# A change to a kernel

A Trainium2 kernel in raw Bass. Each change is traced through the code before it is run; then its result is given, and at the end why.

## The inputs

The reference program's inputs, by name, type and shape:

~~~text
x: float32 [32, 128, 128]
ctx_1024: float32 [32, 128, 128]
mask_BxS2_fk1: float32 [32, 128]
L0_xattn_Wq: float32 [128, 128]
L0_xattn_bq: float32 [128]
L0_xattn_Wk: float32 [128, 128]
L0_xattn_bk: float32 [128]
L0_xattn_Wv: float32 [128, 128]
L0_xattn_bv: float32 [128]
L0_xattn_Wo: float32 [128, 128]
L0_xattn_bo: float32 [128]
L0_ffn_gate_w: float32 [32, 128]
L0_ffn_w1: float32 [32, 128, 96]
L0_ffn_w3: float32 [32, 128, 96]
L0_ffn_w2: float32 [32, 96, 128]
L0_ffn_e_bias: float32 [32]
L1_xattn_Wq: float32 [128, 1024]
L1_xattn_Wk: float32 [128, 1024]
L1_xattn_Wv: float32 [128, 1024]
L1_xattn_Wo: float32 [1024, 128]
L1_ffn_gate_w: float32 [128, 8]
L1_ffn_w1: float32 [8, 128, 64]
L1_ffn_w3: float32 [8, 128, 64]
L1_ffn_w2: float32 [8, 64, 128]
L1_ffn_ws1: float32 [128, 128]
L1_ffn_ws3: float32 [128, 128]
L1_ffn_ws2: float32 [128, 128]
~~~

## The kernel

This version passes the check below. Parts that the changes do not touch are left out, as marked.

~~~python
import concourse.bass as bass
from concourse import mybir
from contextlib import ExitStack
import math
import numpy as np
F32 = mybir.dt.float32
F32R = mybir.dt.float32r
F16 = mybir.dt.float16
I32 = mybir.dt.int32
U32 = mybir.dt.uint32
ACT = mybir.ActivationFunctionType
ALU = mybir.AluOpType
AX = mybir.AxisListType
B, S, D = 32, 128, 128
P = 128
H = 16
D0, D1 = D // H, 64
GB = 4
G = B // GB
EPS = 1e-5
E0, I0, K0 = 32, 96, 4
E1, I1, K1, HS = 8, 64, 2, 128
# ... lines 23 to 25 left out
NONE = -1e30
# ... lines 27 to 34 left out
    g, at = divmod(s + FILL0, 8)
# ... lines 36 to 42 left out
def attention0(nc, mem, psum, x_all, ctx_all, const, w, dram, ctx_rows):
    NP = 2 * B
    FIRST, LAST = -FILL0, NP + 5
    scale = float(np.float32(1.0) / np.sqrt(np.float32(D0)))
    lifted = LN_LIFT / scale
    def sb(name, shape, dt=F32):
        return mem.enter_context(nc.sbuf_tensor(f"{name}_a0", shape, dt))
    def sem(name):
        return mem.enter_context(nc.semaphore(f"{name}_a0"))
    ident = const["ident"]
# ... lines 53 to 64 left out
    rden, att, att_t = sb("rden", [P, H]), sb("att", [P, D]), sb("att_t", [P, D])
# ... lines 66 to 75 left out
    s_rden, s_att, s_att_mm, s_att_t, s_out, s_x = (sem(n) for n in ("rden", "att", "att_mm", "att_t", "out", "x"))
# ... lines 77 to 417 left out
    for kind, lag in (("y", 13), ("l", 14), ("m", 17)):
# ... lines 419 to 421 left out
def places1(first, last):
    place, n = {}, 0
# ... lines 424 to 428 left out
    return place
def grading(nc, mem):
    def sb(name, shape, dt=F32):
        return mem.enter_context(nc.sbuf_tensor(f"{name}_c1", shape, dt))
    tiles = {"xhat2": sb("xhat2", [P, GB, D]), "stats2": sb("stats2", [P, GB, 6]), "meanvar2": sb("meanvar2", [P, GB, 2]),
# ... lines 434 to 443 stand in the diff
    scale = float(np.float32(1.0) / np.sqrt(np.float32(HD)))
    place = places1(FIRST, LAST)
    def sb(name, shape, dt=F32):
        return mem.enter_context(nc.sbuf_tensor(f"{name}_a1", shape, dt))
    def sem(name):
        return mem.enter_context(nc.semaphore(f"{name}_a1"))
    ident, sel, mask = const["ident"], w["sel"], const["mask"]
# ... lines 451 to 462 left out
    att, att_t = sb("att", [P, 2, 512]), sb("att_t", [P, 1024])
    T_BANK, M_BANK, PV = psum[:, 0:2, :], psum[:, 2:4, :], psum[:, 4:6, 0:4 * (HD + 1)]
    SHARED = [psum[:, 6 + n, :] for n in range(RING1)]
    s_set, s_stats, s_mv, s_var, s_rstd, s_xhat = (sem(n) for n in ("set", "stats", "mv", "var", "rstd", "xhat"))
    s_keys, s_vals = [sem(f"keys{n}") for n in range(2)], [sem(f"vals{n}") for n in range(2)]
    s_full, s_upper, s_free = ([sem(f"{n}{i}") for i in range(RING1)] for n in ("full", "upper", "free"))
    s_mm, s_max, s_sc, s_exp, s_pv = (sem(n) for n in ("max_mm", "max", "scores", "exp", "pv"))
    s_den, s_rden, s_att = sem("den"), sem("rden"), sem("att")
    s_fetch, s_add, s_whole = [sem(f"fetch{n}") for n in range(NF1)], sem("add"), sem("whole")
# ... lines 472 to 478 stand in the diff
        b, half = n
        return q[:, b // GB % 2, 4 * half:4 * half + 4, b % GB * P:(b % GB + 1) * P]
# ... lines 481 to 487 stand in the diff
                    sp.wait_ge(s_sc, 8 * (g - 2) + 8)
                for n in range(2):
                    for part, k_half in enumerate((k_a, k_b)):
                        sp.dma_start(k_half[:, g % 2, 4 * n:4 * n + 4, :], keys[g, n, :, part]).then_inc(s_keys[g % 2], 16)
                if g >= 2:
# ... lines 493 to 498 stand in the diff
                bank, n = place[item]
                pe.wait_ge(s_free[bank], n + 1)
            def scores(s):
                b, j = divmod(s, 2)
                tok, par = slice(b % GB * P, (b % GB + 1) * P), b // GB % 2
                await_free(("nmt", b))
                if s:
                    pe.wait_ge(s_exp, s)
                for i in range(4):
                    ch = 4 * j + i
                    for hi_q, hi_k in ((True, True), (False, True), (True, False)):
                        for part in range(2):
                            rows = slice(64 * part, 64 * part + 64)
# ... lines 512 to 514 left out
                    for part in range(2):
                        rows = slice(64 * part, 64 * part + 64)
# ... lines 517 to 519 left out
            def maxima(s):
# ... lines 521 to 527 left out
                for i in range(4):
                    for part in range(2):
                        rows = slice(64 * part, 64 * part + 64)
# ... lines 531 to 547 left out
            def shared(item):
                kind, n = item
                bank, count = place[item]
# ... lines 551 to 556 left out
                elif kind == "q":
                    await_free(("x", n[0]))
                    w_hi, w_lo = w["wq"]
                    for i in range(4):
                        cols, part = slice((4 * n[1] + i) * P, (4 * n[1] + i + 1) * P), o[:, i * P:(i + 1) * P]
# ... lines 562 to 568 left out
                elif kind == "l":
                    await_free(("y", n))
                    for t in range(GB):
                        tok = slice((n * GB + t) * P, (n * GB + t + 1) * P)
                        scored = o[:, t * E1:(t + 1) * E1]
                        nc.tensor.matmul(scored, y[0][:, tok], gate[0][:, :], start=True, stop=False)
                        nc.tensor.matmul(scored, y[0][:, tok], gate[1][:, :], start=False, stop=False)
                        last_ = nc.tensor.matmul(scored, y[1][:, tok], gate[0][:, :], start=False, stop=True)
# ... lines 577 to 584 stand in the diff
                elif kind == "att":
                    b, j = divmod(n, 2)
                    pe.wait_ge(s_att, n + 1)
                    for m in range(4):
                        last_ = nc.tensor.transpose(o[:, m * P:(m + 1) * P],
                                                    att[:, j, m * P:(m + 1) * P], ident[:])
                else:
                    await_free(("att", 2 * n))
                    await_free(("att", 2 * n + 1))
# ... lines 594 to 610 left out
        def _(act):
            def exponentials(s):
# ... lines 613 to 616 left out
                nc.scalar.activation(probs[:, s % 3, :], pair, ACT.Exp, scale=scale).then_inc(s_exp, 1)
            def shared(item):
                kind, n = item
                bank, count = place[item]
# ... lines 621 to 623 left out
                act.wait_ge(s_full[bank], count + 1)
                if kind == "x":
                    nc.scalar.activation(x_hi[:, :], o[:, 0:P], ACT.Copy).then_inc(s_upper[bank], 1)
                elif kind == "q":
                    if n[0] >= 2 * GB:
                        act.wait_ge(s_sc, 2 * (n[0] - 2 * GB) + 2)
                    nc.scalar.activation(queries(q_a, n), o.rearrange("p (c k) -> p c k", k=P), ACT.Copy).then_inc(s_upper[bank], 1)
                elif kind == "y":
                    nc.scalar.activation(y[0][:, n * 512:(n + 1) * 512], o, ACT.Copy).then_inc(s_upper[bank], 1)
                elif kind == "l":
                    if n:
                        act.wait_ge(s_comb, n)
                    nc.scalar.activation(expo[:, :, :], o[:, 0:GB * E1].rearrange("p (t e) -> p t e", e=E1), ACT.Exp,
# ... lines 637 to 646 stand in the diff
                    nc.scalar.activation(negmax_t[:, n % 2, :], o[:, 0:P], ACT.Copy).then_inc(s_free[bank], 1)
                else:
                    b, j = divmod(n, 2)
                    if j == 0 and b:
                        out_bank, out_n = place[("out", b - 1)]
                        act.wait_ge(s_full[out_bank], out_n + 1)
                    nc.scalar.activation(att_t[:, 512 * j:512 * j + 512], o, ACT.Copy).then_inc(s_free[bank], 1)
# ... lines 654 to 661 left out
        def _(dve):
# ... lines 663 to 668 left out
                    last_ = nc.vector.scalar_tensor_tensor(x_b, fetched[:, b % NF1, k, :], chosen["share"][:, b, k:k + 1], x_b,
                                                           ALU.mult, ALU.add)
                    last_.then_inc(s_add if k < K0 - 1 else s_whole, 1)
            def statistics(b):
                dve.wait_ge(s_whole, b + 1)
                nc.vector.bn_stats(stats[:, :], x_all[:, b * D:(b + 1) * D]).then_inc(s_stats, 1)
                dve.wait_ge(s_stats, b + 1)
                if b >= 2:
                    dve.wait_ge(s_xhat, b - 1)
                nc.vector.bn_aggr(meanvar[:, b % 2, :], stats[:, :]).then_inc(s_mv, 1)
            def shared(item):
# ... lines 680 to 686 stand in the diff
                    x_b = x_all[:, n * D:(n + 1) * D]
# ... lines 688 to 694 stand in the diff
                elif kind == "q":
                    last_ = nc.vector.tensor_tensor(queries(q_b, n), o.rearrange("p (c k) -> p c k", k=P), queries(q_a, n),
                                                    ALU.subtract)
# ... lines 698 to 705 stand in the diff
                dve.wait_ge(s_mm, s + 1)
                if j == 0 and b >= 2:
                    bank, n = place[("nmt", b - 2)]
# ... lines 709 to 712 left out
            def attention_out(s):
# ... lines 714 to 723 left out
                dst = att[:, j, :].rearrange("p (i n d) -> p n i d", n=2, d=HD)
# ... lines 725 to 727 left out
            def after(instruction):
                done[0] += 1
                instruction.then_inc(s_choice, 1)
                dve.wait_ge(s_choice, done[0])
# ... lines 732 to 743 left out
            def grade(g):
                bank, n = place[("l", g)]
                dve.wait_ge(s_free[bank], n + 1)
# ... lines 747 to 756 left out
            def share(g):
                after(nc.vector.scalar_tensor_tensor(earned[:, :, :], marked[:, :, 0:E1], 1.5 * NONE, biased[:, :, 0:E1],
                                                     ALU.is_lt, ALU.mult))
                after(nc.vector.tensor_reduce(total[:, :], earned[:, :, :], AX.X, ALU.add))
                after(nc.vector.reciprocal(total[:, :], total[:, :]))
# ... lines 762 to 779 stand in the diff
                    shared(item)
                if 0 <= s - 1 < NP:
                    attention_out(s - 1)
# ... lines 783 to 854 left out
                nc.tensor.transpose(bank[n][:, 0:rows], raw[name], const["ident"][0:rows, 0:rows]).then_inc(s_mm, 1)
# ... lines 856 to 878 left out
def experts0(nc, mem, psum, x_all, ctx_all, const, w, a, dram, chosen, later, kept, last):
    rows_x, rows_y = dram
    keys, vals = kept
    ident = const["ident"]
    def sb(name, shape, dt=F32):
        return mem.enter_context(nc.sbuf_tensor(f"{name}_x0", shape, dt))
    def sem(name):
        return mem.enter_context(nc.semaphore(f"{name}_x0"))
# ... lines 887 to 895 left out
    with ExitStack() as routing:
        def rt(name, shape, dt=F32):
            return routing.enter_context(nc.sbuf_tensor(f"{name}_r0", shape, dt))
        def rsem(name):
            return routing.enter_context(nc.semaphore(f"{name}_r0"))
# ... lines 901 to 906 left out
        half = rt("half", [P, 192], F16)
        ABOVE, UP_TO, BELOW = half[:, 0:128], half[0:E0, 128:160], half[0:E0, 160:192]
        ones16, zeros = rt("ones16", [P, P], F16), rt("zeros", [P, 2, 2 * D], F16)
# ... lines 910 to 913 left out
        rows = rt("rows", [P, 2, GB, 2, D], F16)
        turned = rt("turned", [P, 2, GB, 2, P], F16)
        score, biased = rt("score", [P, 2, GB, E0]), rt("biased", [P, GB, E0 + 4])
        top8, top, marked = rt("top8", [P, GB, 8]), rt("top", [P, GB, 8]), rt("marked", [P, GB, E0 + 4])
        mark = rt("mark", [P, 2, GB, E0], F16)
        earned, total, comb = rt("earned", [P, GB, E0]), rt("total", [P, GB]), rt("comb", [P, GB, E0])
# ... lines 920 to 936 left out
        CNT, ROW, PAD_COUNT = psum[:, 4, 0:128], psum[:, 4, 128:508], psum[:, 4, 508:509]
# ... lines 938 to 953 left out
        with nc.Block() as block:
# ... lines 955 to 1034 left out
                        nc.tensor.matmul(o, turned[:, g % 2, t, 0, :], w["gate"][0][:, :], start=True, stop=False)
                        nc.tensor.matmul(o, turned[:, g % 2, t, 0, :], w["gate"][1][:, :], start=False, stop=False)
                        last_ = nc.tensor.matmul(o, turned[:, g % 2, t, 1, :], w["gate"][0][:, :], start=False, stop=True)
# ... lines 1038 to 1154 left out
            def _(dve):
                done = [0]
                def after(instruction):
                    done[0] += 1
                    instruction.then_inc(s_c, 1)
                    dve.wait_ge(s_c, done[0])
# ... lines 1161 to 1230 left out
                    after(nc.vector.tensor_reduce(chosen["share"][:, g * GB:(g + 1) * GB, :], same[:, :, :, :], AX.X, ALU.add))
                def split(n, views):
                    src, hi, lo = views
# ... lines 1234 to 1286 left out
            def _(pool):
# ... lines 1288 to 1299 left out
                for g in range(G):
# ... lines 1301 to 1304 left out
                    for t in range(GB):
# ... lines 1306 to 1311 left out
                        for k in range(K0):
                            nc.gpsimd.indirect_dma_start(
                                rows_x, bass.IndirectOffsetOnAxis(ap=index[:, g * GB + t, k:k + 1], axis=0),
                                rows[:, g % 2, t, :, :].rearrange("p h d -> p (h d)"), None).then_inc(s_scatter[g % 2], 16)
    LAG = 2
    with ExitStack() as tiles:
        def tl(name, shape, dt=F32):
            return tiles.enter_context(nc.sbuf_tensor(f"{name}_t0", shape, dt))
        def tsem(name):
            return tiles.enter_context(nc.semaphore(f"{name}_t0"))
        listed = tl("listed", [P, 4, 2, 2, 2 * D], F16)
        turned = tl("turned", [P, 2, 2, 2, TILE], F16)
# ... lines 1324 to 1334 stand in the diff
        s_listed, s_store = [tsem(f"listed{n}") for n in range(4)], [tsem(f"store{n}") for n in range(2)]
        XT = [psum[:, n, :].bitcast(F16) for n in range(2)]
        GT, UP, Y = ([psum[:, n + m, :] for m in range(2)] for n in (2, 4, 6))
        with nc.Block() as block:
            @block.sync
            def _(sp):
# ... lines 1341 to 1356 left out
                for n, name in ((0, "1"), (1, "3")):
                    sp.dma_start(raw_last[:, n, 0:routed].rearrange("p (e i) -> p e i", i=I1),
                                 a["L1_ffn_w" + name].rearrange("e h i -> h e i")).then_inc(s_last, 16)
                    sp.dma_start(raw_last[:, n, routed:NF], a["L1_ffn_ws" + name]).then_inc(s_last, 16)
                sp.dma_start(raw_last[:, 2, 0:routed].rearrange("p (c d) -> p c d", d=D),
# ... lines 1362 to 1368 stand in the diff
                sp.wait_ge(s_store[1], 16 * (PAIRS // 2))
            @block.tensor
            def _(pe):
# ... lines 1372 to 1401 left out
                def down(q):
# ... lines 1403 to 1405 left out
                    for i in range(2):
                        hi = record_flat[0:I0, 4 * I0:][:, bass.ds(at[q, i], D)]
                        lo = record_flat[0:I0, 4 * I0 + D:][:, bass.ds(at[q, i], D)]
                        for j in range(2):
                            n = 2 * i + j
                            o, cols = Y[q % 2][:, n * D:(n + 1) * D], slice(n * P, (n + 1) * P)
# ... lines 1412 to 1426 left out
            def _(act):
                def finish(q):
# ... lines 1429 to 1431 left out
                    nc.scalar.activation(result[:, q % 2, :, :].rearrange("p i d -> p (i d)"), Y[q % 2][:, :],
                                         ACT.Copy).then_inc(s_result, 1)
# ... lines 1434 to 1436 left out
                for q in range(PAIRS + LAG + 1):
                    if q < PAIRS:
                        act.wait_ge(s_gate, q + 1)
                        if q >= 2:
                            act.wait_ge(s_hid, q - 1)
                        nc.scalar.activation(gate[:, q % 2, :], GT[q % 2][0:I0, :], ACT.Silu).then_inc(s_silu, 1)
# ... lines 1443 to 1449 stand in the diff
                        act.wait_ge(s_hid, q + 1)
                        if q >= 3:
                            act.wait_ge(s_down, q - 2)
                        nc.scalar.activation(h_hi[:, q % 3, :], hidden[:, q % 2, :], ACT.Copy).then_inc(s_hh, 1)
            @block.vector
            def _(dve):
# ... lines 1456 to 1474 left out
                        last_ = nc.vector.tensor_copy(chosen["row"][:, :, :], packed8[:, :, 0:K0])
                    last_.then_inc(s_packed, 1)
                copy(0)
                for q in range(PAIRS):
# ... lines 1479 to 1481 left out
                    dve.wait_ge(s_silu, q + 1)
                    if q >= 2:
                        dve.wait_ge(s_hl, q - 1)
                    nc.vector.tensor_tensor(hidden[:, q % 2, :], UP[q % 2][0:I0, :], gate[:, q % 2, :],
                                            ALU.mult).then_inc(s_hid, 1)
                    if q % 2 == 1 and 5 <= q < 5 + 2 * 7:
                        pack(q // 2 - 2)
                    if q % 4 == 0 and 12 <= q < 12 + 4 * len(lowers):
                        dve.wait_ge(s_last_hi, q // 4 - 2)
                        src, hi = uppers[q // 4 - 3]
                        nc.vector.tensor_tensor(lowers[q // 4 - 3], src, hi, ALU.subtract)
            @block.gpsimd
            def _(pool):
                for q in range(PAIRS):
# ... lines 1496 to 1498 left out
                    nc.gpsimd.tensor_tensor(h_lo[:, q % 3, :], hidden[:, q % 2, :], h_hi[:, q % 3, :],
                                            ALU.subtract).then_inc(s_hl, 1)
# ... lines 1501 to 1507 stand in the diff
        return mem.enter_context(nc.semaphore(f"{name}_f1"))
# ... lines 1509 to 1532 stand in the diff
            def up(n):
                g, k = units[n]
                a, cols = slice(k * P, (k + 1) * P), slice(g * 512, (g + 1) * 512)
                if n >= 2:
                    pe.wait_ge(s_silu, n - 1)
                for (hi, lo), dst, done in ((w["w1"], GATE[n % 2], s_g), (w["w3"], UP[n % 2], s_u)):
                    if done is s_u and n >= 2:
                        pe.wait_ge(s_hid, n - 1)
# ... lines 1541 to 1555 stand in the diff
                a = slice(k * P, (k + 1) * P)
                pe.wait_ge(s_wl, n + 1)
                if k == 0 and g >= 2:
                    pe.wait_ge(s_x, g - 1)
# ... lines 1560 to 1566 left out
                last_.then_inc(s_y, 1)
# ... lines 1568 to 1570 left out
                    last_ = nc.tensor.transpose(SPARE[:, t * P:(t + 1) * P], xhat2[:, t, :], const["ident"][:])
                last_.then_inc(s_full, 1)
            def logits_late():
                pe.wait_ge(s_free, 1)
                hi, lo = w["gate"]
                for t in range(GB):
                    tok = slice(((G - 1) * GB + t) * P, ((G - 1) * GB + t + 1) * P)
                    o = SPARE[:, t * E1:(t + 1) * E1]
                    nc.tensor.matmul(o, y[0][:, tok], hi[:, :], start=True, stop=False)
                    nc.tensor.matmul(o, y[0][:, tok], lo[:, :], start=False, stop=False)
                    last_ = nc.tensor.matmul(o, y[1][:, tok], hi[:, :], start=False, stop=True)
                last_.then_inc(s_full, 1)
# ... lines 1583 to 1590 stand in the diff
                    up(n)
                if n >= 2:
                    down(n - 2)
# ... lines 1594 to 1600 left out
        def _(act):
            def upper(n):
                g, k = units[n]
                if n >= WRING:
                    act.wait_ge(s_y, n - WRING + 1)
                if k < ROUTED:
                    act.wait_ge(s_a, shares(n) + 1)
                    src = weighted[:, n % 3, :]
                else:
                    act.wait_ge(s_hid, n + 1)
                    src = hidden[:, n % 3, :]
                nc.scalar.activation(w_hi[:, n % WRING, :], src, ACT.Copy).then_inc(s_wh, 1)
            for n in range(len(units)):
                act.wait_ge(s_g, n + 1)
                if n >= 2:
                    act.wait_ge(s_hid, n - 1)
                nc.scalar.activation(gate_act[:, n % 2, :], GATE[n % 2], ACT.Silu).then_inc(s_silu, 1)
                if n:
                    upper(n - 1)
                if n == 3:
                    act.wait_ge(s_full, 1)
                    nc.scalar.activation(y[0][:, LATE], SPARE, ACT.Copy).then_inc(s_upper, 1)
                if n == 5:
                    act.wait_ge(s_full, 2)
                    nc.scalar.activation(expo[:, :, :], SPARE[:, 0:GB * E1].rearrange("p (t e) -> p t e", e=E1), ACT.Exp,
# ... lines 1626 to 1633 stand in the diff
            def add(g):
                dve.wait_ge(s_y, CHUNKS * g + CHUNKS)
                rows = x_all[:, g * 512:(g + 1) * 512]
                nc.vector.tensor_tensor(rows, YB[g % 2], rows, ALU.add).then_inc(s_x, 1)
            done = [1 + 8 * (G - 1)]
            def after(instruction):
                done[0] += 1
                instruction.then_inc(s_choice, 1)
                dve.wait_ge(s_choice, done[0])
# ... lines 1643 to 1651 left out
            def grade_late():
                dve.wait_ge(s_free, 2)
# ... lines 1654 to 1660 left out
                for t in range(GB):
                    last_ = nc.vector.match_replace(marked[:, t, :], top[:, t, :], biased[:, t, :], 2.0 * NONE)
                after(last_)
            def share_late():
                after(nc.vector.scalar_tensor_tensor(earned[:, :, :], marked[:, :, 0:E1], 1.5 * NONE, biased[:, :, 0:E1],
# ... lines 1666 to 1674 stand in the diff
                dve.wait_ge(s_silu, n + 1)
                dve.wait_ge(s_u, n + 1)
                if n >= 3:
# ... lines 1678 to 1687 stand in the diff
                    dve.wait_ge(s_upper, 1)
                    nc.vector.tensor_tensor(y[1][:, LATE], SPARE, y[0][:, LATE], ALU.subtract).then_inc(s_free, 1)
                if n == 5:
# ... lines 1691 to 1699 stand in the diff
            def normal_late():
                pool.wait_ge(s_mv2, G)
                nc.gpsimd.tensor_tensor(vareps2[:, :], meanvar2[:, :, 1], const["eps"][:, :].broadcast_to([P, GB]),
# ... lines 1703 to 1713 left out
            for n, (g, k) in enumerate(units):
                pool.wait_ge(s_wh, n + 1)
                src = weighted if k < ROUTED else hidden
                nc.gpsimd.tensor_tensor(w_lo[:, n % WRING, :], src[:, n % 3, :], w_hi[:, n % WRING, :],
# ... lines 1718 to 1729 stand in the diff
        psum = mem.enter_context(nc.psum_tensor("psum", [P, 8, 512], F32))
        bank = [psum[:, i, :] for i in range(8)]
        x_all = sb("x_all", [P, B * D])
        ctx_all = sb("ctx_all", [P, B * D])
# ... lines 1734 to 1740 stand in the diff
        s_in, s_mk = (mem.enter_context(nc.semaphore(n)) for n in ("inputs", "mask_tr"))
        bo0 = sb("bo0", [P, D])
        const["s_power"] = mem.enter_context(nc.semaphore("power_set"))
        maskt = sb("mask_rows", [B, P])
        const["s_rest"] = mem.enter_context(nc.semaphore("inputs_rest"))
        s_raw = mem.enter_context(nc.semaphore("raw_in"))
# ... lines 1747 to 1751 left out
        with nc.Block() as block:
            @block.sync
            def _(sp):
                def rows(t, first, last):
                    return t[:, first * D:last * D].rearrange("p (b d) -> p b d", d=D)
                x_rows, ctx_rows = a["x"].rearrange("b s d -> s b d"), a["ctx_1024"].rearrange("b s d -> s b d")
                sp.dma_start(rows(x_all, 0, GB), x_rows[:, 0:GB, :]).then_inc(s_in, 16)
                for dst, src in ((const["ident"][:, :], a["c_ident"]), (raw0["wq"], a["L0_xattn_Wq"]),
                                 (raw0["wk"], a["L0_xattn_Wk"]), (raw0["wv"], a["L0_xattn_Wv"]),
                                 (raw0["wo"], a["L0_xattn_Wo"]), (raw0["gate"], a["L0_ffn_gate_w"]),
# ... lines 1762 to 1775 stand in the diff
                nc.vector.memset(const["eps"][:, :], EPS)
                nc.vector.memset(const["unit"][:, :], 1.0)
                nc.vector.memset(const["ones"][:, :], 0.0).then_inc(const["s_power"], 1)
# ... lines 1779 to 1784 left out
        with ExitStack() as scope:
            def sc(name, shape, dt=F32):
                return scope.enter_context(nc.sbuf_tensor(name, shape, dt))
            w = {n: (sc(f"{n}0_hi", [P, P], F32R), sc(f"{n}0_lo", [P, P], F32R)) for n in ("wq", "wk", "wv")}
            w |= {"wo": sc("wo0", [P, D]), "bias": bias0, "bo": bo0, "gate": gate0}
            layer0_weights(nc, scope, bank, const, w, raw0, s_raw)
            attention0(nc, scope, psum, x_all, ctx_all, const, w, spill, a["ctx_1024"].rearrange("b s d -> s b d"))
        first.close()
# ... lines 1793 to 1813 stand in the diff
    ident = np.eye(P, dtype=f)
    rows = np.arange(P)
# ... lines 1816 to 1826 stand in the diff
    route[0:E0, 128:160] = e[:, None] <= e[None, :]
    route[0:E0, 160:192] = TILE * (e[:, None] < e[None, :])
    route[:, 192:224] = e * STRIDE + 1
    route[:, 224:256] = TILE * e
    route[:, 256:256 + TILES] = np.arange(TILES)
    route[:, 256 + TILES:256 + 2 * TILES] = TILE * np.arange(TILES)
# ... lines 1833 to 1840 stand in the diff
    nc = bacc.Bacc("TRN2", target_bir_lowering=False, num_devices=1)
    arrays = {n: np.ascontiguousarray(v) for n, v in inputs.items()}
    arrays.update(constants())
    args = {n: nc.dram_tensor(n, v.shape, F32, kind="ExternalInput").ap() for n, v in arrays.items()}
    out = nc.dram_tensor("out", (B, S, D), F32, kind="ExternalOutput").ap()
    spill = (nc.dram_tensor("narrow_q", (2, P, 2, 512), F16, kind="Internal").ap(),
             nc.dram_tensor("narrow_k", (2, P, 2, 512), F16, kind="Internal").ap())
    kept = (nc.dram_tensor("keys1", (G, 2, P, 2, 4, 512), F16, kind="Internal").ap(),
# ... lines 1849 to 1854 stand in the diff
~~~

## The check

Each version is built for the chip and then run in the instruction-level simulator with its race detector on. The run must end, and the outputs must be finite and agree with the reference within bounds. A version can fail by a data race, a semaphore race, a deadlock, NaN or inf, wrong values, a read of memory that it has not written, or a refusal by the build. The simulator fills memory that was never written with NaN and refuses most reads of bytes that still belong to an earlier tile. The race detector takes semaphore waits and drains, with what follows from them, as order. Queue order serves between TensorE's matmuls and transposes, except in the row-tile case below; on another engine it does not order a compute instruction's write after an earlier compute instruction's read, whatever the distance. It also counts as data races, when nothing orders them, two engines on one PSUM bank and 32-partition quadrant, reads included; two matmuls from different row tiles of one tiling mode into one bank and quadrant; and two Pool instructions in which different Q7 cores both read or both write the same 16 partitions, the cores being counted from each operand's start partition. A wait on an engine's compute instruction covers its earlier compute instructions. Most reads of SBUF or PSUM bytes last written under another tensor's name are refused, padding included.

## Change 1, to the kernel above

~~~diff
--- before.py
+++ after.py
@@ -434,10 +434,10 @@
              "vareps2": sb("vareps2", [P, GB]), "rstd2": sb("rstd2", [P, GB]), "expo": sb("expo", [P, GB, E1]),
              "biased": sb("biased", [P, GB, E1 + 4]), "top8": sb("top8", [P, GB, 8]), "top": sb("top", [P, GB, 8]),
              "marked": sb("marked", [P, GB, E1 + 4]), "earned": sb("earned", [P, GB, E1]), "total": sb("total", [P, GB]),
-             "comb": sb("comb", [P, GB, 2, 16]), "comb_up": sb("comb_up", [32, 512], F16)}
+             "comb": sb("comb", [P, GB, E1]), "comb_rows": sb("comb_rows", [E1, 512])}
     names = ("stats2", "mv2", "rstd2", "xhat2", "choice", "comb")
     return tiles, [mem.enter_context(nc.semaphore(f"{n}_c1")) for n in names]
-def attention1(nc, mem, psum, x_all, const, w, rows_y, chosen, kept, gate, y, comb_t, graded):
+def attention1(nc, mem, psum, x_all, const, w, rows_y, chosen, kept, gate, y, spread, graded):
     NP = 2 * B
     FIRST, LAST = -10, NP + 3
     HD = D1
@@ -472,7 +472,8 @@
     tiles, (s_stats2, s_mv2, s_rstd2, s_xhat2, s_choice, s_comb) = graded
     xhat2, stats2, meanvar2, vareps2, rstd2 = (tiles[n] for n in ("xhat2", "stats2", "meanvar2", "vareps2", "rstd2"))
     expo, biased, top8, top, marked = (tiles[n] for n in ("expo", "biased", "top8", "top", "marked"))
-    earned, total, comb, comb_up = (tiles[n] for n in ("earned", "total", "comb", "comb_up"))
+    earned, total, comb, comb_rows = (tiles[n] for n in ("earned", "total", "comb", "comb_rows"))
+    share_rows, first_share, s_kept, s_first = spread
     def lane(part, i):
         return slice(part * 512 + i * P, part * 512 + (i + 1) * P)
     def queries(q, n):
@@ -481,7 +482,7 @@
     with nc.Block() as block:
         @block.sync
         def _(sp):
-            for g in range(G):
+            def load_keys_values(g):
                 if g == 1:
                     sp.wait_ge(s_mm, 1)
                 if g >= 2:
@@ -493,6 +494,23 @@
                     sp.wait_ge(s_pv, 8 * (g - 2) + 8)
                 for n in range(2):
                     sp.dma_start(v_x[:, g % 2, 2 * n:2 * n + 2, :, :], vals[g, n]).then_inc(s_vals[g % 2], 16)
+            def keep_shares(g):
+                bank, n = place[("m", g)]
+                sp.wait_ge(s_free[bank], n + 1)
+                if g:
+                    sp.wait_ge(s_kept, 16 * g)
+                sp.dma_start(share_rows[g], comb_rows[:, :]).then_inc(s_kept, 16)
+            for g in range(G + 3):
+                if g < G:
+                    load_keys_values(g)
+                if 0 <= g - 3 < G - 1:
+                    keep_shares(g - 3)
+                if g == 4:
+                    sp.wait_ge(s_kept, 16)
+                    for half in range(2):
+                        sp.dma_start(*share_parts(share_rows, first_share, 0, half)).then_inc(s_first, 16)
+            sp.wait_ge(s_kept, 16 * (G - 1))
+            sp.wait_ge(s_first, 32)
         @block.tensor
         def _(pe):
             def await_free(item):
@@ -577,8 +595,7 @@
                 elif kind == "m":
                     pe.wait_ge(s_comb, n + 1)
                     for t in range(GB):
-                        last_ = nc.tensor.transpose(o[0:32, t * P:(t + 1) * P],
-                                                    comb[:, t, :, :].rearrange("p a e -> p (a e)"), ident[:])
+                        last_ = nc.tensor.transpose(o[0:E1, t * P:(t + 1) * P], comb[:, t, :], ident[:])
                 elif kind == "nmt":
                     pe.wait_ge(s_max, 2 * n + 2)
                     last_ = nc.tensor.transpose(o[:, 0:P], negmax[:, n % 2, :], ident[:])
@@ -637,10 +654,8 @@
                                          scale=-1.0).then_inc(s_free[bank], 1)
                 elif kind == "m":
                     if n:
-                        old_bank, old = place[("m", n - 1)]
-                        act.wait_ge(s_free[old_bank], old + 1)
-                    nc.scalar.activation(comb_up[:, :], o[0:32, :], ACT.Copy,
-                                         scale=const["low_comb1"][:, :]).then_inc(s_upper[bank], 1)
+                        act.wait_ge(s_kept, 16 * n)
+                    nc.scalar.activation(comb_rows[:, :], o[0:E1, :], ACT.Copy).then_inc(s_free[bank], 1)
                 elif kind == "nmt":
                     if n >= 2:
                         act.wait_ge(s_sc, 2 * (n - 2) + 2)
@@ -680,7 +695,7 @@
                 kind, n = item
                 bank, count = place[item]
                 o = SHARED[bank]
-                if kind in ("nmt", "att", "l"):
+                if kind in ("nmt", "att", "l", "m"):
                     return
                 if kind == "out":
                     dve.wait_ge(s_full[bank], count + 1)
@@ -688,7 +703,7 @@
                     last_ = nc.vector.tensor_tensor(x_b, o[:, 0:D], x_b, ALU.add)
                 else:
                     uppers = sum(1 for i, (bk, c) in place.items()
-                                 if bk == bank and c <= count and i[0] in ("x", "q", "y", "m"))
+                                 if bk == bank and c <= count and i[0] in ("x", "q", "y"))
                     dve.wait_ge(s_upper[bank], uppers)
                 if kind == "x":
                     last_ = nc.vector.tensor_tensor(x_lo[:, :], o[:, 0:P], x_hi[:, :], ALU.subtract)
@@ -698,8 +713,6 @@
                 elif kind == "y":
                     tok = slice(n * 512, (n + 1) * 512)
                     last_ = nc.vector.tensor_tensor(y[1][:, tok], o, y[0][:, tok], ALU.subtract)
-                elif kind == "m":
-                    last_ = nc.vector.tensor_tensor(comb_t[0:32, n * 512:(n + 1) * 512], o[0:32, :], comb_up[:, :], ALU.subtract)
                 last_.then_inc(s_free[bank], 1)
             def maxima(s):
                 b, j = divmod(s, 2)
@@ -762,18 +775,13 @@
                 if g:
                     bank, n = place[("m", g - 1)]
                     dve.wait_ge(s_full[bank], n + 1)
-                for half in range(2):
-                    last_ = nc.vector.tensor_tensor(comb[:, :, half, 0:E1], earned[:, :, :],
-                                                    total[:, :].unsqueeze(2).broadcast_to([P, GB, E1]), ALU.mult)
+                last_ = nc.vector.tensor_tensor(comb[:, :, :], earned[:, :, :],
+                                                total[:, :].unsqueeze(2).broadcast_to([P, GB, E1]), ALU.mult)
                 last_.then_inc(s_comb, 1)
             nc.vector.memset(negmax[:, :, :], 0.0).then_inc(s_set, 1)
             dve.wait_ge(s_set, 1)
             nc.vector.memset(biased[:, :, E1:E1 + 4], NONE)
-            nc.vector.memset(top[:, :, K1:8], NONE)
-            nc.vector.memset(comb[:, :, :, :], 1.0)
-            for row in range(32, P, 32):
-                last_ = nc.vector.memset(comb_t[row:row + 32, :], 0.0)
-            after(last_)
+            after(nc.vector.memset(top[:, :, K1:8], NONE))
             for s in range(FIRST, LAST):
                 head, tail = work1(s)
                 for item in head:
@@ -1324,11 +1332,11 @@
         gate, hidden = tl("gate", [I0, 2, 512]), tl("hidden", [I0, 2, 512])
         h_hi, h_lo = tl("h_hi", [I0, 3, 512], F16), tl("h_lo", [I0, 3, 512], F16)
         result = tl("result", [P, 2, 4, D])
-        raw_last, raw_gate, raw_pick = tl("raw_last", [P, 3, NF]), tl("raw_gate", [P, E1]), tl("raw_pick", [P, CHUNKS, P])
+        raw_last, raw_gate = tl("raw_last", [P, 3, NF]), tl("raw_gate", [P, E1])
         s_last, s_last_hi, s_packed = tsem("last"), tsem("last_hi"), tsem("packed")
         packed, packed8 = tl("packed", [P, B, E0]), tl("packed8", [P, B, 8])
         uppers = [(raw_last[:, n, :], last[name][0][:, :]) for n, name in enumerate(("w1", "w3", "w2"))]
-        uppers += [(raw_gate[:, :], last["gate"][0][:, :]), (raw_pick[:, :, :], last["pick"][:, :, :])]
+        uppers += [(raw_gate[:, :], last["gate"][0][:, :])]
         lowers = [last[name][1][:, :] for name in ("w1", "w3", "w2", "gate")]
         s_turn, s_turned, s_gate, s_up, s_silu, s_hid, s_hh, s_hl, s_down, s_result = (
             tsem(n) for n in ("turn", "turned", "gate", "up", "silu", "hid", "h_hi", "h_lo", "down", "result"))
@@ -1362,7 +1370,6 @@
                              a["L1_ffn_w2"].rearrange("e i h -> (e i) h").rearrange("(c p) h -> p c h", p=P)).then_inc(s_last, 16)
                 sp.dma_start(raw_last[:, 2, routed:NF], a["L1_ffn_ws2"]).then_inc(s_last, 16)
                 sp.dma_start(raw_gate[:, :], a["L1_ffn_gate_w"]).then_inc(s_last, 16)
-                sp.dma_start(raw_pick[:, :, :], a["c_pick1"]).then_inc(s_last, 16)
                 for q in range(4, PAIRS):
                     load(q)
                 sp.wait_ge(s_store[0], 16 * (PAIRS // 2))
@@ -1443,7 +1450,7 @@
                     if q >= LAG + 1:
                         finish(q - LAG - 1)
                     if q % 4 == 2 and 8 <= q < 8 + 4 * len(uppers):
-                        act.wait_ge(s_last, 16 * 8)
+                        act.wait_ge(s_last, 16 * 7)
                         src, hi = uppers[q // 4 - 2]
                         nc.scalar.activation(hi, src, ACT.Copy).then_inc(s_last_hi, 1)
                     if q < PAIRS:
@@ -1501,7 +1508,10 @@
 NF = E1 * I1 + HS
 CHUNKS = NF // P
 WRING = 5
-def ffn1(nc, mem, bank, x_all, w, y, comb_t, out, const, graded):
+def share_parts(share_rows, tile, g, half):
+    src = share_rows[g].rearrange("(k e) n -> e k n", e=2)[half].unsqueeze(0)
+    return tile[half * I1:half * I1 + I1, :, :], src.broadcast_to([I1, E1 // 2, 512])
+def ffn1(nc, mem, bank, x_all, w, y, spread, out, const, graded):
     def sb(name, shape, dt=F32):
         return mem.enter_context(nc.sbuf_tensor(f"{name}_f1", shape, dt))
     def sem(name):
@@ -1509,24 +1519,24 @@
     gate_act, hidden = sb("gate_act", [P, 2, 512]), sb("hidden", [P, 3, 512])
     weighted = sb("weighted", [P, 3, 512])
     w_hi, w_lo = sb("w_hi", [P, WRING, 512], F16), sb("w_lo", [P, WRING, 512], F16)
-    s_g, s_silu, s_u, s_cm, s_a, s_wh, s_wl, s_y, s_x, s_hid = (
-        sem(n) for n in ("gate_mm", "silu", "up_mm", "comb_mm", "weighed", "weighed_hi", "weighed_lo", "down", "x", "hid"))
+    s_g, s_silu, s_u, s_a, s_wh, s_wl, s_y, s_x, s_hid = (
+        sem(n) for n in ("gate_mm", "silu", "up_mm", "weighed", "weighed_hi", "weighed_lo", "down", "x", "hid"))
     s_store = sem("store")
+    share_rows, first_share, s_kept, s_first = spread
+    share = [first_share] + [sb(f"share{g}", [P, E1 // 2, 512]) for g in range(1, G)]
+    s_share = [sem(f"share{n}") for n in range(2)]
     s_full, s_upper, s_free = (sem(n) for n in ("last_full", "last_upper", "last_free"))
     tiles, (s_stats2, s_mv2, s_rstd2, s_xhat2, s_choice, s_comb) = graded
     xhat2, stats2, meanvar2, vareps2, rstd2 = (tiles[n] for n in ("xhat2", "stats2", "meanvar2", "vareps2", "rstd2"))
     expo, biased, top8, top, marked = (tiles[n] for n in ("expo", "biased", "top8", "top", "marked"))
-    earned, total, comb, comb_up = (tiles[n] for n in ("earned", "total", "comb", "comb_up"))
-    GATE, UP, CB, YB = [bank[0], bank[1]], [bank[2], bank[3]], [bank[4], bank[5]], [bank[6], bank[7]]
+    earned, total, comb, comb_rows = (tiles[n] for n in ("earned", "total", "comb", "comb_rows"))
+    GATE, UP, YB = [bank[0], bank[1]], [bank[2], bank[3]], [bank[6], bank[7]]
     SPARE = bank[5]
     LATE = slice((G - 1) * 512, G * 512)
     ROUTED = CHUNKS - 1
     units = [(g, k) for g in range(G) for k in range(CHUNKS)]
     def shares(n):
         return n // CHUNKS * ROUTED + min(n % CHUNKS, ROUTED)
-    TWO = 4 * ROUTED
-    def share_bank(m):
-        return CB[0 if m < TWO else m % 2]
     with nc.Block() as block:
         @block.tensor
         def _(pe):
@@ -1541,15 +1551,6 @@
                     nc.tensor.matmul(dst, hi[:, a], y[0][:, cols], start=True, stop=False)
                     nc.tensor.matmul(dst, lo[:, a], y[0][:, cols], start=False, stop=False)
                     nc.tensor.matmul(dst, hi[:, a], y[1][:, cols], start=False, stop=True).then_inc(done, 1)
-                if k < ROUTED:
-                    m = shares(n)
-                    if 1 <= m <= TWO:
-                        pe.wait_ge(s_a, m)
-                    elif m == TWO + 1:
-                        pe.wait_ge(s_free, 3)
-                    elif m:
-                        pe.wait_ge(s_a, m - 1)
-                    nc.tensor.matmul(share_bank(m), w["pick"][:, k, :], comb_t[:, cols], start=True, stop=True).then_inc(s_cm, 1)
             def down(n):
                 g, k = units[n]
                 hi, lo = w["w2"]
@@ -1583,8 +1584,7 @@
             def shares_late():
                 pe.wait_ge(s_comb, G)
                 for t in range(GB):
-                    last_ = nc.tensor.transpose(SPARE[0:32, t * P:(t + 1) * P],
-                                                comb[:, t, :, :].rearrange("p a e -> p (a e)"), const["ident"][:])
+                    last_ = nc.tensor.transpose(SPARE[0:E1, t * P:(t + 1) * P], comb[:, t, :], const["ident"][:])
                 last_.then_inc(s_full, 1)
             for n in range(len(units) + 2):
                 if n < len(units):
@@ -1626,8 +1626,7 @@
                                          scale=-1.0).then_inc(s_free, 1)
                 if n == 8:
                     act.wait_ge(s_full, 3)
-                    nc.scalar.activation(comb_up[:, :], SPARE[0:32, :], ACT.Copy,
-                                         scale=const["low_comb1"][:, :]).then_inc(s_upper, 1)
+                    nc.scalar.activation(comb_rows[:, :], SPARE[0:E1, :], ACT.Copy).then_inc(s_upper, 1)
             upper(len(units) - 1)
         @block.vector
         def _(dve):
@@ -1666,9 +1665,8 @@
                                                      ALU.is_lt, ALU.mult))
                 after(nc.vector.tensor_reduce(total[:, :], earned[:, :, :], AX.X, ALU.add))
                 after(nc.vector.reciprocal(total[:, :], total[:, :]))
-                for half in range(2):
-                    last_ = nc.vector.tensor_tensor(comb[:, :, half, 0:E1], earned[:, :, :],
-                                                    total[:, :].unsqueeze(2).broadcast_to([P, GB, E1]), ALU.mult)
+                last_ = nc.vector.tensor_tensor(comb[:, :, :], earned[:, :, :],
+                                                total[:, :].unsqueeze(2).broadcast_to([P, GB, E1]), ALU.mult)
                 last_.then_inc(s_comb, 1)
             statistics_late()
             for n, (g, k) in enumerate(units):
@@ -1678,10 +1676,12 @@
                     dve.wait_ge(s_wl, n - 2)
                 nc.vector.tensor_tensor(hidden[:, n % 3, :], UP[n % 2], gate_act[:, n % 2, :], ALU.mult).then_inc(s_hid, 1)
                 if k < ROUTED:
-                    m = shares(n)
                     dve.wait_ge(s_hid, n + 1)
-                    dve.wait_ge(s_cm, m + 1)
-                    nc.vector.tensor_tensor(weighted[:, n % 3, :], share_bank(m), hidden[:, n % 3, :], ALU.mult).then_inc(s_a, 1)
+                    if k == 0 and g == 0:
+                        dve.wait_ge(s_first, 32)
+                    elif k == 0:
+                        dve.wait_ge(s_share[g % 2], 32 * ((g + 1) // 2))
+                    nc.vector.tensor_tensor(weighted[:, n % 3, :], share[g][:, k, :], hidden[:, n % 3, :], ALU.mult).then_inc(s_a, 1)
                 if k == 2 and g:
                     add(g - 1)
                 if n == 3:
@@ -1691,9 +1691,6 @@
                     grade_late()
                 if n == 6:
                     share_late()
-                if n == 8:
-                    dve.wait_ge(s_upper, 2)
-                    nc.vector.tensor_tensor(comb_t[0:32, LATE], SPARE[0:32, :], comb_up[:, :], ALU.subtract).then_inc(s_free, 1)
             add(G - 1)
         @block.gpsimd
         def _(pool):
@@ -1718,12 +1715,23 @@
                                         ALU.subtract).then_inc(s_wl, 1)
         @block.sync
         def _(sp):
+            def load_shares(g):
+                if g >= 3:
+                    sp.wait_ge(s_share[g % 2], 32 * ((g - 1) // 2))
+                for half in range(2):
+                    sp.dma_start(*share_parts(share_rows, share[g], g, half)).then_inc(s_share[g % 2], 16)
+            for g in range(1, G - 1):
+                load_shares(g)
+            sp.wait_ge(s_upper, 2)
+            sp.dma_start(share_rows[G - 1], comb_rows[:, :]).then_inc(s_kept, 16)
+            sp.wait_ge(s_kept, 16 * G)
+            load_shares(G - 1)
             for g in range(G):
                 sp.wait_ge(s_x, g + 1)
                 sp.dma_start(out[:, g * GB:(g + 1) * GB, :],
                              x_all[:, g * GB * D:(g + 1) * GB * D].rearrange("p (b d) -> p b d", d=D)).then_inc(s_store, 16)
             sp.wait_ge(s_store, 16 * G)
-def program(nc, a, out, spill, lists, kept):
+def program(nc, a, out, spill, lists, kept, shares):
     with ExitStack() as mem:
         def sb(name, shape, dt=F32):
             return mem.enter_context(nc.sbuf_tensor(name, shape, dt))
@@ -1734,7 +1742,6 @@
         const = {
             "ident": sb("ident", [P, P]), "power": sb("power", [P, 1]), "ones": sb("ones", [P, P]), "eps": sb("eps", [P, 1]),
             "mask": sb("mask", [P, B]), "unit": sb("unit", [P, H]),
-            "low_comb1": sb("low_comb1", [32, 1]),
         }
         gate0 = sb("gate0_hi", [P, E0], F16), sb("gate0_lo", [P, E0], F16)
         chosen = {"row": sb("chosen_row", [P, B, K0], U32), "share": sb("chosen_share", [P, B, K0])}
@@ -1762,14 +1769,13 @@
                                  (raw0["bv"], a["L0_xattn_bv"].unsqueeze(1)), (raw0["bo"], a["L0_xattn_bo"].unsqueeze(0)),
                                  (bias0[:, 0:1], a["L0_xattn_bq"].unsqueeze(1)), (bias0[:, 1:2], a["L0_xattn_bk"].unsqueeze(1))):
                     sp.dma_start(dst, src).then_inc(s_raw, 16)
-                for dst, src in ((rows(ctx_all, 0, GB), ctx_rows[:, 0:GB, :]), (maskt[:, :], a["mask_BxS2_fk1"]),
-                                 (const["low_comb1"][:, :], a["c_low_comb1"])):
+                for dst, src in ((rows(ctx_all, 0, GB), ctx_rows[:, 0:GB, :]), (maskt[:, :], a["mask_BxS2_fk1"])):
                     sp.dma_start(dst, src).then_inc(s_in, 16)
                 sp.dma_start(rows(x_all, GB, B), x_rows[:, GB:B, :]).then_inc(const["s_rest"], 16)
             @block.tensor
             def _(pe):
                 pe.wait_ge(s_raw, 16 * 10)
-                pe.wait_ge(s_in, 16 * 4)
+                pe.wait_ge(s_in, 16 * 3)
                 nc.tensor.transpose(bank[0][:, 0:B], maskt[:, :], const["ident"][0:B, 0:B]).then_inc(s_mk, 1)
             @block.vector
             def _(dve):
@@ -1793,21 +1799,22 @@
         def at(name, shape, dt=F16):
             return mem.enter_context(nc.sbuf_tensor(name, shape, dt))
         last = {n: (at(f"{n}f_hi", [P, NF]), at(f"{n}f_lo", [P, NF])) for n in ("w1", "w3", "w2")}
-        last |= {"gate": (at("gate1_hi", [P, E1]), at("gate1_lo", [P, E1])), "pick": at("pick1", [P, CHUNKS, P])}
+        last |= {"gate": (at("gate1_hi", [P, E1]), at("gate1_lo", [P, E1]))}
         attending = ExitStack()
         later = {"wq": tuple(attending.enter_context(nc.sbuf_tensor(f"wq1_{n}", [P, H * D1], F16)) for n in ("hi", "lo")),
                  "wo": attending.enter_context(nc.sbuf_tensor("wo1", [P, H * D1 // P, D], F32)),
                  "sel": attending.enter_context(nc.sbuf_tensor("sel1", [P, 8, P], F16))}
         with ExitStack() as scope:
             experts0(nc, scope, psum, x_all, ctx_all, const, {"gate": gate0}, a, lists, chosen, later, kept, last)
-        comb_t = attending.enter_context(nc.sbuf_tensor("comb_t", [P, B * S], F16))
+        spread = (shares, attending.enter_context(nc.sbuf_tensor("share0", [P, E1 // 2, 512], F32)),
+                  *(attending.enter_context(nc.semaphore(n)) for n in ("shares_kept", "shares_first")))
         graded = grading(nc, attending)
         halves = ctx_all[:, :].bitcast(F16)
         y = halves[:, 0:B * S], halves[:, B * S:2 * B * S]
         with ExitStack() as scope:
-            attention1(nc, scope, psum, x_all, const, later, lists[1], chosen, kept, last["gate"], y, comb_t, graded)
+            attention1(nc, scope, psum, x_all, const, later, lists[1], chosen, kept, last["gate"], y, spread, graded)
         with ExitStack() as scope:
-            ffn1(nc, scope, bank, x_all, last, y, comb_t, out.rearrange("b s d -> s b d"), const, graded)
+            ffn1(nc, scope, bank, x_all, last, y, spread, out.rearrange("b s d -> s b d"), const, graded)
         attending.close()
 def constants():
     f = np.float32
@@ -1816,11 +1823,6 @@
     sel1 = np.zeros((P, 8, P), f)
     for m in range(8):
         sel1[rows % 64 == m, m, :] = 1
-    pick1 = np.zeros((P, (E1 * I1 + HS) // P, P), f)
-    for n in range(E1 * I1 + HS):
-        e = n // I1 if n < E1 * I1 else E1
-        for h in range(2):
-            pick1[h * 16 + e, n // P, n % P] = 1
     route = np.zeros((P, 256 + 2 * TILES + 2), f)
     route[:, 0:128] = rows[:, None] < rows[None, :]
     e = np.arange(E0)
@@ -1833,8 +1835,7 @@
     for n in range(2):
         route[:, 256 + 2 * TILES + n] = rows % E0 * STRIDE + (rows // E0 * 2 + n) * WINDOW
     return {"c_ident": ident, "c_sel1": sel1,
-            "c_pick1": pick1, "c_route": route,
-            "c_low_comb1": (np.arange(32) >= 16).astype(f)[:, None]}
+            "c_route": route}
 def kernel(**inputs):
     import concourse.bacc as bacc
     from concourse.bass_utils import run_bass_kernel_spmd
@@ -1849,6 +1850,7 @@
             nc.dram_tensor("values1", (G, 2, P, 2, H, D1 + 1), F32, kind="Internal").ap())
     lists = (nc.dram_tensor("rows_x", (E0 * STRIDE + TILE, 2 * D), F16, kind="Internal").ap(),
              nc.dram_tensor("rows_y", (TILES * TILE, D), F32, kind="Internal").ap())
-    program(nc, args, out, spill, lists, kept)
+    shares = nc.dram_tensor("shares1", (G, E1, 512), F32, kind="Internal").ap()
+    program(nc, args, out, spill, lists, kept, shares)
     r = run_bass_kernel_spmd(nc, [arrays], core_ids=[0])
     return r.results[0]["out"]
~~~

### Trace

1. Hunks in order.
 - `grading`: `comb` becomes [P, GB, E1]; `comb_up` becomes `comb_rows` [8, 512] F32.
 - `attention1`: takes `spread` (DRAM `share_rows`, tile `first_share`, `s_kept`, `s_first`) instead of `comb_t`. SP gains `keep_shares` and the load of group 0.
 - Item "m": PE transposes 8 columns, ACT copies to `comb_rows` and increments `s_free`, DVE returns early and "m" leaves the `uppers` count.
 - `share` writes `comb` once; the memsets of `comb` and `comb_t` go.
 - `experts0`: `raw_pick`, its DMA and its upper go; the wait on `s_last` is 16 * 7.
 - `ffn1`: the `pick` matmuls, `s_cm` and `CB` go; tiles `share[g]` and `s_share[0..1]` arrive; SP loads the shares.
 - `program`/`constants`: `low_comb1` and `c_pick1` go, the `s_in` wait is 16 * 3, and DRAM `shares1` (8, 8, 512) is added.

2. "m" in `attention1`. PE waits `s_comb, n + 1` and transposes `comb[:, t, :]`, [128, 8], into `o[0:E1, t*P:(t+1)*P]`, so [8, 128] each, four filling 512 columns of quadrant 0 in one bank. ACT waits `s_full[bank], count + 1`, copies `o[0:E1, :]` and increments `s_free[bank]` once. DVE used to give that one increment and now returns, so each item still adds one. Does a DVE wait still expect "m" in `s_upper`? The sum is now over ("x", "q", "y"), and ACT's "m" no longer increments `s_upper`; both sides dropped it.

3. Overwrite of `comb_rows`. For n = 1 ACT waits `s_kept, 16`, the completion of keep_shares(0). For n = 6 it waits 96, which is groups 0 to 5. `keep_shares(g)` waits for `s_free` of its own "m", and before g = 1 for 16, so at most one of these DMAs is in flight on `s_kept`. The Trainium skill's DMA page warns that two DMAs in flight on one semaphore can satisfy a wait early. Here each is issued only after the previous full count, so no wait can be met by mixed parts.

4. Can the new SP order deadlock? In iteration g, `load_keys_values(g)` precedes `keep_shares(g-3)`. ACT at "m" n needs keep(n-1), in iteration n+2, behind load(n+2), which waits `s_sc` and `s_pv` of 8n+8. Those are the scores and values of groups up to n. The "m" of group n depends on the finished attention of group n, so these counts are already owed earlier; no cycle. In the other direction, load(g+1) stands behind keep(g-3). With lag 17 that "m" falls near s = 8(g-3)+17 = 8g-7, while group g+1 is scored from s = 8g+8. Even seven steps later it would still be in time. The placement lines are left out, but the margin is about 11 steps, since the maxima of group g+1 read its keys from s = 8g+4. keep(6) comes at iteration 9, inside range(11).

5. First share tile. At g = 4, keep(1) has already been issued after a wait for 16, so share_rows[0] has landed. Two DMAs fill partitions 0–63 and 64–127 of `share0` and bring `s_first` to 32. The block end waits `s_kept` 16 * 7 = 112 and `s_first` 32; nothing is left in flight when the scope's SBUF is reused.

6. `share_parts` shapes. (8, 512) becomes (2, 4, 512) by "(k e) n -> e k n", row = 2k + e; `[half]` gives (4, 512), then (1, 4, 512) broadcast to (64, 4, 512). The destination `tile[64*half:64*half+64, :, :]` has the same shape. The old pick used e = n // 64, so chunk k held experts 2k and 2k+1: agreement. A source may repeat elements in a DMA by the Trainium skill's DMA rules; the destination names each once. Each run is 2 KiB, with few descriptors.

7. Values. The old rows 0–15 and 16–31 carried upper and lower F16 parts whose sum approximated the share. The new path keeps F32 throughout, hence no loss.

8. Semaphore counts of `s_share`. Loads 1, 3, 5, 7 use index 1 and 2, 4, 6 index 0. Before g = 3 SP waits 32, g = 4: 32, g = 5: 64, g = 6: 64, g = 7: 32 * (6 // 2) = 96. The DVE waits 32 * ((g + 1) // 2): g = 1: 32, g = 2: 32, g = 3: 64, g = 6: 96, g = 7: 128. Each equals all loads of that parity through g, and a later load starts only after that total. Group 0 uses `s_first`, 32.

9. The late group. DVE's share_late at n = 6 gives `s_comb` 8; PE transposes to `SPARE`, `s_full` 3; ACT at n = 8 writes `comb_rows`, `s_upper` 2. SP then stores share_rows[7], `s_kept` 112 + 16 = 128 = 16 * G, then loads share[7]. Could SP starve DVE before that? Units 0–3 use `share0`, units 5–8 group 1, whose load is queued before the `s_upper` wait. Output stores come later, but only they wait on them, and `add` waits for none of them.

10. Waits removed in `ffn1`. PE lost the waits on `s_a` and `s_free` 3: they guarded banks 4 and 5 as share banks, which no matmul now writes except `SPARE` itself. UP and GATE keep `s_hid` and `s_silu`, YB keeps `s_x`. DVE lost `s_cm`; its operand is now SBUF. `weighted` and `hidden` slots are reused after `dve.wait_ge(s_wl, n - 2)`: unit n-3's `s_wl` follows `s_wh`, which follows `s_a`, so that also orders DVE's own earlier read of `hidden`. The last wait on `s_free` is 2, met by the y and exponent increments.

11. Initialisation. Of the tiles of `grading`, only the `top` and `biased` pads need memsets; `after` on the last still adds one to `s_choice`, so `1 + 8 * (G - 1)` holds. The new `comb` is written whole, `comb_rows` whole, each `share[g]` whole by its two DMAs under its own name.

12. Counts elsewhere. `s_last`: four + w2 + ws2 + gate = 7. `uppers` has four entries, and `lowers` waits for 1 to 4. `s_in`: x, ctx, mask = 3. Any `s_in` wait in the unseen lines of that block is not visible.

13. Space. `share0` takes 4*512*4 = 8192 bytes, the size of `comb_t`. In `ffn1` seven more take 57344; with x and ctx 32768, weights 7680, the attending tensors about 24000 and working tiles 26624, the total is near 150 KB, well under 208 KiB. In `attention1` the footprint shrinks.

14. The DVE multiply has two SBUF inputs starting at partition 0, a legal pair. The riskiest new access is the DMA read of `comb_rows` against ACT's next write, and `act.wait_ge(s_kept, 16 * n)` closes it. SP's interleaving follows as the next risk and closes by step 4. No fault was found; the version should pass.

Verdict before the run: it passes the check (chance of passing: 88 in 100).

### Result

The version passed the check. It also gave the right result on a Trainium2 chip.

## Why change 1 passed

A near version deadlocked:

~~~text
DeadlockException: Deadlock detected!
simulate(): machine quiescent with 8 timeline(s) still parked — deadlock:
  Core 0: PE is stuck at I-70 (Matmult, kernel.py:1775): inputs (Sem100) is 48 and must be >= 64. Everything found on this core that adds to it has run; SP I-64 (DMACopy, kernel.py:1769) is the last in program order.
  Core 0: ACT is stuck at I-86 (EventSemaphore, just before kernel.py:870): barrier_Pool_Activation_PE_DVE_SP_release (Sem97) is 0 and must be >= 1. PL I-95 (EventSemaphore) would add 4, but comes 1 instruction after I-94, where PL is stuck; 6 more instructions would add to it.
[cut]
~~~

From that version to this one:

~~~diff
--- before.py
+++ after.py
@@ -1525,5 +1525,5 @@
     share_rows, first_share, s_kept, s_first = spread
     share = [first_share] + [sb(f"share{g}", [P, E1 // 2, 512]) for g in range(1, G)]
-    s_share = [s_first] + [sem(f"share{g}") for g in range(1, G)]
+    s_share = [sem(f"share{n}") for n in range(2)]
     s_full, s_upper, s_free = (sem(n) for n in ("last_full", "last_upper", "last_free"))
     tiles, (s_stats2, s_mv2, s_rstd2, s_xhat2, s_choice, s_comb) = graded
@@ -1678,6 +1678,8 @@
                 if k < ROUTED:
                     dve.wait_ge(s_hid, n + 1)
-                    if k == 0:
-                        dve.wait_ge(s_share[g], 32)
+                    if k == 0 and g == 0:
+                        dve.wait_ge(s_first, 32)
+                    elif k == 0:
+                        dve.wait_ge(s_share[g % 2], 32 * ((g + 1) // 2))
                     nc.vector.tensor_tensor(weighted[:, n % 3, :], share[g][:, k, :], hidden[:, n % 3, :], ALU.mult).then_inc(s_a, 1)
                 if k == 2 and g:
@@ -1715,6 +1717,8 @@
         def _(sp):
             def load_shares(g):
+                if g >= 3:
+                    sp.wait_ge(s_share[g % 2], 32 * ((g - 1) // 2))
                 for half in range(2):
-                    sp.dma_start(*share_parts(share_rows, share[g], g, half)).then_inc(s_share[g], 16)
+                    sp.dma_start(*share_parts(share_rows, share[g], g, half)).then_inc(s_share[g % 2], 16)
             for g in range(1, G - 1):
                 load_shares(g)
@@ -1772,5 +1776,5 @@
             def _(pe):
                 pe.wait_ge(s_raw, 16 * 10)
-                pe.wait_ge(s_in, 16 * 4)
+                pe.wait_ge(s_in, 16 * 3)
                 nc.tensor.transpose(bank[0][:, 0:B], maskt[:, :], const["ident"][0:B, 0:B]).then_inc(s_mk, 1)
             @block.vector
~~~

The easiest break was the removed input load. `const["low_comb1"]` was one of the DMAs counted by `s_in`. Without it the printed loads on that semaphore are the first `x` rows, `ctx` and the mask, 3 × 16 = 48. The transpose of `maskt` must therefore wait with `pe.wait_ge(s_in, 16 * 3)`.

The near version still had `16 * 4`. Its message matches: PE's Matmult is stuck with `inputs` (Sem100) "is 48 and must be >= 64", and everything that adds to it has run, an SP DMACopy last. ACT's barrier line is a consequence, since the block cannot end. The deciding rule comes from the code and the message: a wait may not exceed the sum of the increments. The Trainium skill adds that a DMA counts 16.

The other lines of that diff, one semaphore per group against two by parity, play no part in the message. The near version stopped in the first block, so its per-group semaphores were not run.

The added paths hold in this version by `act.wait_ge(s_kept, 16 * n)` before `comb_rows` is overwritten, and by `sp.wait_ge(s_share[g % 2], 32 * ((g - 1) // 2))`, which keeps two loads of one parity from overlapping. Removing either was not run.

The trace in hindsight. Step 12 decided it: "`s_in`: x, ctx, mask = 3" gives 48, exactly the value in the near version's message, although step 14 ranked the `comb_rows` reuse as the riskiest place.

Step 10 is false in "follows `s_wh`, which follows `s_a`" for units with k = 4, 8 of the 40: there `upper` waits `act.wait_ge(s_hid, n + 1)`. DVE reads no `hidden` in those units, so the conclusion stands.

The counts in step 8 (32, 32, 64, 64, 96 for SP; up to 128 for DVE) recount correctly, as do the 57344 and 26624 bytes of step 13.

Step 4 rested on left-out placement lines, and step 12 left open other waits on `s_in`. The pass settles both for the simulator's run; the chip result was also right.

To carry over. When a change removes a DMA load, recount every wait on that load's semaphore against the increments that remain, including waits in set-up blocks far from the feature being removed.
